# A change to a kernel

A Trainium2 kernel in raw Bass. Each change is traced through the code before it is run; then its result is given, and at the end why.

## The inputs

From the reference program:

~~~python
kernel_name = 'mk_macaron_d2_jaxref_r8_35ed95'
~~~

The reference program's inputs, by name, type and shape:

~~~text
L0_attn_x: float32 [8, 256, 256]
L0_attn_w_qkv: float32 [256, 768]
L0_attn_w_proj: float32 [256, 256]
L0_ffn_w1: float32 [1024, 256]
L0_ffn_b1: float32 [1024]
L0_ffn_w2: float32 [256, 1024]
L0_ffn_b2: float32 [256]
L1_attn_w_qkv: float32 [256, 768]
L1_attn_w_g: float32 [256, 256]
L1_attn_w_proj: float32 [256, 256]
L1_attn_gn_weight: float32 [256]
L1_attn_gn_bias: float32 [256]
L1_ffn_gate_w: float32 [626, 256]
L1_ffn_gate_b: float32 [626]
L1_ffn_vector_pool: float32 [625, 33, 256]
~~~

## The kernel

This version passes the check below. Parts that the changes do not touch are left out, as marked.

~~~python
from contextlib import ExitStack
import concourse.bass as bass
import numpy as np
from concourse import mybir
P = 128
NB, T, D = 8, 256, 256
H, HD = 16, 16
F = 1024
NV, NL, LAYER = 625, 33, 16
KT = D // P
TT = T // P
FT = F // P
NS = NV + 1
NSH = NS // 2
LN_EPS = 1e-5
QUANT_EPS = 1e-8
PAIRS = H // 2
QUADS = H // 4
# ... lines 19 to 27 left out
RMAX = bass.bass_isa.ReduceOp.max
RADD = bass.bass_isa.ReduceOp.add
# ... lines 30 to 37 left out
def constants():
# ... lines 39 to 44 left out
    pair = (head_rows % HD) // 2
    tables[0, 0] = np.cos(angle)[:, pair].T[:, None, None, :]
    tables[0, 1] = np.sin(angle)[:, pair].T[:, None, None, :]
    half = np.arange(0, D, 2, dtype=f)
    grow = ((half + f(0.4 * D)) / f(1.4 * D)).astype(f)
    scale = grow[None, :].astype(np.float64) ** (t[:, None] / f(512.0)).astype(np.float64)
# ... lines 51 to 53 left out
    for tile in range(KT):
        feature = P * tile + head_rows
        g = gamma[feature // HD][:, None]
        for which, sign in ((0, 1.0), (1, -1.0)):
            decay = g ** (sign * (t[None, :].astype(np.float64) - T / 2))
            tables[1, 0, :, which, tile] = (np.cos(angle) * scale)[:, feature // 2].T * decay
            tables[1, 1, :, which, tile] = (np.sin(angle) * scale)[:, feature // 2].T * decay
# ... lines 61 to 67 left out
    minus = np.zeros((P, H, P), np.float16)
    for h in range(H):
        minus[[h, H + h, 2 * H + h], h, :] = -1.0
# ... lines 71 to 73 left out
    return {"c_ident": np.eye(P, dtype=f), "c_tables": tables, "c_pick": pick.reshape(P, -1),
            "c_minus": minus.reshape(P, -1), "c_causal": causal, "c_three": three}
def macaron_kernel(nc, a, out, schedule=SCHEDULE):
    ctx = ExitStack()
    with ctx:
# ... lines 79 to 124 left out
        kstack = part(kst, 0, [NB, PAIRS, 2, T], F16)
        qstack = part(qst, 0, [NB, PAIRS, T], F16)
# ... lines 127 to 140 left out
        minus = part(late, 12288, [H, P], F16)
# ... lines 142 to 148 left out
        oT = part(turned_x, 0, [2, QUADS, T])
# ... lines 150 to 152 left out
        mT = sb("mT", [P, 2, T], BF16)
# ... lines 154 to 171 left out
        def sc(i):
            return small[:, i:i + 1]
        H_SCALE, Y_SCALE, S_SCALE = 0, 1, (2, 3)
        ps = ctx.enter_context(nc.psum_tensor("ps", [P, 8, 512], F32))
        def bank(i, *shape):
            v = ps[:, i, :]
            if not shape:
                return v
            names = "abcd"[:len(shape)]
            return v.rearrange(f"p ({' '.join(names)}) -> p {' '.join(names)}",
                               **{c: s for c, s in zip(names, shape)})
        tr_bank = bank(0, KT, T)
# ... lines 184 to 198 left out
        s_done, max_done, m_step, m_ready, m_turned, mT_ready, st_done, exp_done = (
            sem(n) for n in ("s_done", "max_done", "m_step", "m_ready", "m_turned", "mT_ready", "st_done", "exp_done"))
        vaug_ready, pv_done, o_kept, o_turned, recip_done, normed = (
            sem(n) for n in ("vaug_ready", "pv_done", "o_kept", "o_turned", "recip_done", "normed"))
# ... lines 203 to 210 left out
        from_one = (o_turned, y_done, keep_added, x_ready, picked, normed, hl_done, hh_done, gated, centred)
        def wait(eng, s, value):
            if not (isinstance(value, int) and value <= 0):
                eng.wait_ge(s, value + (1 if s in from_one else 0))
# ... lines 215 to 231 left out
        def following(b):
            return not isinstance(b, int) or b + 1 < NB
        def present(b):
            return not isinstance(b, int) or b < NB
        def preceding(b):
            return not isinstance(b, int) or b >= 1
        def tiles(b):
            return bass.ds(b * TT, TT)
        def tile(b, j):
            return bass.ds(b * TT + j, 1)
# ... lines 242 to 245 left out
        def _(sp):
# ... lines 247 to 256 left out
            for dst, name in ((picks[:].bitcast(F16), "c_pick"),
                              (minus.rearrange("p a b -> p (a b)"), "c_minus"),
                              (three[:], "c_three")):
                sp.dma_start(dst, a[name]).then_inc(in_const, 16)
# ... lines 261 to 290 left out
        def _(pe):
# ... lines 292 to 298 left out
            def ffn(r):
                l, u = NORM_OF["ffn", r], UPDATE_OF["ffn", r]
                def up(b, p):
# ... lines 302 to 304 left out
                    if r == 0 and isinstance(b, int) and b == 0:
                        pe.wait_ge(w1_quantized, 1)
                    for q in range(FT // 2):
                        wait(pe, gelu_done, n * 4 + (q - 3))
                        for f2 in range(2):
                            ft = 2 * q + f2
                            for i, (k, xx) in enumerate((k, xx) for k in range(KT) for xx in (xh, xl)):
                                m = nc.tensor.matmul(bank(1 + q, 2, T)[:, f2, :], w1q[:, k, ft * P:(ft + 1) * P],
                                                     xx[:, p, k, :], start=(i == 0), stop=(i == 2 * KT - 1))
                        m.then_inc(h_done, 1)
                def down(b, p):
                    n = b + r * NB
                    if r == 0 and isinstance(b, int) and b == 0:
                        pe.wait_ge(w2_quantized, 1)
                    wait(pe, x_ready, b + u * NB)
                    for q in range(2):
                        wait(pe, hl_done, n * 2 + (q + 1))
                        for j in range(TT):
                            for ft in range(FT // 2 * q, FT // 2 * (q + 1)):
                                for hx in (hh, hl):
                                    m = nc.tensor.matmul(bank(5 + j)[:, 0:D], hx[:, p, ft, j * P:(j + 1) * P], w2q[:, ft, :],
# ... lines 326 to 328 left out
                def step(b, p, h):
                    if present(b):
                        up(b, p)
                    if following(b):
                        turn(b + (l * NB + 1), 1 - p)
                    if preceding(b):
                        down(b - 1, 1 - p)
                pipeline(pe, step)
            def project(r):
# ... lines 338 to 343 left out
                def heads(b, p):
                    n = b + r * NB
                    wait(pe, xT_ready, b + (l * NB + 1))
                    for i, (w, c0) in enumerate(((wqkv, 0), (wrot, 0), (wqkv, D), (wrot, D))):
                        wait(pe, multiplied, n * 4 + (i - 3))
                        for c in range(KT):
                            for k in range(KT):
                                m = nc.tensor.matmul(bank(1 + i, KT, T)[:, c, :], w[:, k, c0 + c * P:c0 + (c + 1) * P],
                                                     xT[:, p, k, :], start=(k == 0), stop=(k == KT - 1))
                        m.then_inc(projected, 1)
                def tokens(w, c0, m0, p):
                    wait(pe, vg_kept, m0)
                    for j in range(TT):
                        for k in range(KT):
                            m = nc.tensor.matmul(bank(5, TT, D)[:, j, :], xT[:, p, k, j * P:(j + 1) * P],
                                                 w[:, k, c0:c0 + D], start=(k == 0), stop=(k == KT - 1))
                    m.then_inc(vg_done, 1)
                def stacks(b, p):
                    n = b + r * NB
                    wait(pe, rl_ready, n + 1)
                    for s in range(8):
                        which, c, i0 = s // 4, (s // 2) % 2, 2 * (s % 2)
                        wait(pe, stacked_act, n * 8 + (s + 1))
                        if s in (0, 1, 6, 7):
                            wait(pe, stacked_dve, n * 4 + {0: 1, 1: 2, 6: 3, 7: 4}[s])
                        for i in range(2):
                            for lo, src in enumerate((rh, rl)):
                                m = nc.tensor.matmul(bank(6 + s % 2, 2, T)[:, i, :], pick[:, which, lo, i0 + i, :],
                                                     src[:, p, which, c, :], start=(lo == 0), stop=(lo == 1))
                        m.then_inc(picked, 1)
                turn(l * NB, 0)
                def step(b, p, h):
                    if present(b):
                        heads(b, p)
                    if following(b):
                        turn(b + (l * NB + 1), 1 - p)
                    if preceding(b):
                        stacks(b - 1, 1 - p)
                    if present(b):
                        if r == 0:
                            tokens(wqkv, 2 * D, b, p)
                        else:
                            tokens(wqkv, 2 * D, b * 2 + NB, p)
                            tokens(wg, 0, b * 2 + (NB + 1), p)
                pipeline(pe, step)
# ... lines 389 to 398 stand in the diff
                        wait(pe, normed, b * 2 + j)
                    else:
                        wait(pe, centred, b * 2 + j)
                    for q in range(QUADS):
                        m = nc.tensor.transpose(bank(7)[:, q * P:(q + 1) * P], oT[:, p, q, j * P:(j + 1) * P], ident[:])
                    m.then_inc(o_turned, 1)
# ... lines 405 to 417 stand in the diff
                m.then_inc(pv_done, 1)
            def attend():
                def first_scores(b, lo, hi):
                    for s in range(lo, hi):
                        j, pair = s // PAIRS, s % PAIRS
                        wait(pe, max_done, b * 16 + (s - 1))
                        for e in range(2):
                            m = nc.tensor.matmul(bank(s % 2, 2, T)[:, e, :], qstack[:, bass.ds(b, 1), pair, j * P:(j + 1) * P],
                                                 kstack[:, bass.ds(b, 1), pair, e, :], start=True, stop=True)
                        m.then_inc(s_done, 1)
                def turn_max(b, p):
                    wait(pe, m_ready, b + 1)
                    wait(pe, mT_ready, b)
                    wait_apart(pe, normed, b * 2 - 2)
                    for j in range(TT):
# ... lines 433 to 475 stand in the diff
                    for i, (kj, tj) in enumerate(((0, 0), (0, 1), (1, 1))):
                        if i == 0:
                            wait(pe, masked, b * 8 + (2 * q - 2))
                            wait(pe, copied, b * 4 + (q - 1))
                        for g in range(4):
                            pair, e = (4 * q + g) // 2, g % 2
                            m = nc.tensor.matmul(bank(3 * (q % 2) + i, 4, P)[:, g, :],
                                                 kstack[:, bass.ds(b, 1), pair, e, kj * P:(kj + 1) * P],
                                                 qstack[:, bass.ds(b, 1), pair, tj * P:(tj + 1) * P], start=True, stop=True)
                        m.then_inc(rs_done, 1)
                def weigh(b, p, q):
                    wait(pe, masked, b * 8 + (2 * q + 2))
                    wait(pe, copied, b * 4 + (q + 1))
                    values(b, p, q, 1)
                stacks_done(1)
                def step(b, p, h):
                    if present(b):
                        scores_T(b, p, 0)
                        scores_T(b, p, 1)
                        weigh(b, p, 0)
                    if preceding(b):
                        turn_heads(b - 1, 1 - p, 1)
                    if present(b):
                        scores_T(b, p, 2)
                        weigh(b, p, 1)
                        scores_T(b, p, 3)
                        weigh(b, p, 2)
                        weigh(b, p, 3)
                pipeline(pe, step)
            def output(r):
# ... lines 506 to 515 left out
                def step(b, p, h):
                    if following(b):
                        turn_out(b + 1, 1 - p)
                    if present(b):
                        wait(pe, oT_ready, b + (r * NB + 1))
                        wait(pe, x_ready, b + (u * NB - 1))
                        for j in range(TT):
                            for k in range(KT):
                                m = nc.tensor.matmul(bank(1 + p, TT, D)[:, j, :], xT[:, p, k, j * P:(j + 1) * P],
                                                     wproj[:, k, :], start=(k == 0), stop=(k == KT - 1))
                        m.then_inc(out_done, 1)
                pipeline(pe, step)
            def gate(r):
# ... lines 529 to 533 left out
                def step(b, p, h):
                    if present(b):
                        n = b + r * NB
                        wait(pe, xT_ready, b + (l * NB + 1))
                        for j in range(TT):
                            wait(pe, sc_kept, n * 2 + (j - 1))
                            for half in range(2):
                                dst = bank(1 + 2 * j + half)[:, 0:NSH]
                                cols = slice(half * NSH, (half + 1) * NSH)
                                for k in range(KT):
                                    nc.tensor.matmul(dst, xT[:, p, k, j * P:(j + 1) * P], gatew[r][:, k, cols],
                                                     start=(k == 0), stop=False)
                                m = nc.tensor.matmul(dst, three[:], gateb[:, cols], start=False, stop=True)
                            m.then_inc(sc_done, 1)
                            if j == 0 and following(b):
                                turn(b + (l * NB + 1), 1 - p)
# ... lines 550 to 565 left out
        def _(act):
            copy = nc.scalar.activation
            def keep_turned(n, p):
                wait(act, turned, n + 1)
                nc.scalar.activation(xT[:, p], tr_bank, ACT.Copy).then_inc(xT_ready, 1)
            def ffn(r):
                l = NORM_OF["ffn", r]
                def parts(b, p):
                    wait(act, turned, b + (l * NB + 1))
                    nc.scalar.activation(xh[:, p], tr_bank, ACT.Copy, scale=XN_SCALE).then_inc(xT_ready, 1)
                def gelu(b, p):
# ... lines 577 to 579 left out
                    for q in range(FT // 2):
                        wait(act, h_done, n * 4 + (q + 1))
                        for f2 in range(2):
                            ft = 2 * q + f2
                            m = nc.scalar.activation(hf[:, p, ft, :], bank(1 + q, 2, T)[:, f2, :], ACT.Gelu,
                                                     bias=b1s[:, ft:ft + 1], scale=1.0 / XN_SCALE)
                        m.then_inc(gelu_done, 1)
                parts(0, 0)
                def step(b, p, h):
                    if present(b):
                        gelu(b, p)
                    if following(b):
                        parts(b + 1, 1 - p)
                pipeline(act, step)
            def project(r):
# ... lines 595 to 597 left out
                def high(b, p):
# ... lines 599 to 601 left out
                    nc.scalar.activation(rh[:, p], turn1, ACT.Copy).then_inc(rh_ready, 1)
                def stacks(b):
                    n = b + r * NB
                    for s in range(8):
                        which, pair = s // 4, 2 * (s % 4)
                        wait(act, picked, n * 8 + (s + 1))
                        if which == 0:
                            m = nc.scalar.activation(qstack[:, bass.ds(b, 1), pair:pair + 2, :], bank(6 + s % 2, 2, T), ACT.Copy)
                        else:
                            m = nc.scalar.activation(kstack[0:64, bass.ds(b, 1), pair:pair + 2, 0, :],
                                                     bank(6 + s % 2, 2, T)[0:64], ACT.Copy)
                        m.then_inc(stacked_act, 1)
                def keep(dst, func, b, m0):
                    wait(act, vg_done, m0 + 1)
                    nc.scalar.activation(dst[:, tiles(b), :], bank(5, TT, D), func).then_inc(vg_kept, 1)
                keep_turned(l * NB, 0)
                def step(b, p, h):
                    if following(b):
                        keep_turned(b + (l * NB + 1), 1 - p)
                    if preceding(b):
                        stacks(b - 1)
                    if present(b):
                        high(b, p)
                        if r == 0:
                            keep(vout, ACT.Copy, b, b)
                        else:
                            keep(vout, ACT.Copy, b, b * 2 + NB)
                            keep(silug, ACT.Silu, b, b * 2 + (NB + 1))
                pipeline(act, step)
            def keep_heads(b, p, q, r):
                n = b + r * NB
# ... lines 633 to 648 stand in the diff
                                             ACT.Exp, scale=sc(S_SCALE[0])).then_inc(exp_done, 1)
                keep_max(0, 0)
# ... lines 651 to 665 stand in the diff
                    wait(act, rs_done, b * 12 + (3 * q + 2))
                    wait(act, pv_done, b * QUADS + (NB * QUADS + q - 1))
                    nc.scalar.activation(probs[:, q % 2, 0, :, P:T], bank(3 * (q % 2) + 1, 4, P), ACT.Copy).then_inc(copied, 1)
                def step(b, p, h):
                    if present(b):
                        past(b, 0)
                        past(b, 1)
                        keep_heads(b, p, 0, 1)
                        past(b, 2)
                        keep_heads(b, p, 1, 1)
                        past(b, 3)
                        keep_heads(b, p, 2, 1)
                        keep_heads(b, p, 3, 1)
                pipeline(act, step)
            def output(r):
                def keep_out(b, p):
                    wait(act, out_turned, b + (r * NB + 1))
                    nc.scalar.activation(xT[:, p], tr_bank, ACT.Copy).then_inc(oT_ready, 1)
                keep_out(0, 0)
                def step(b, p, h):
                    if following(b):
                        keep_out(b + 1, 1 - p)
                pipeline(act, step)
            def gate(r):
                l = NORM_OF["gate", r]
                def keeping(b, p):
                    wait(act, keep_ready, b + (r * NB + 1))
                    for j in range(TT):
                        xj = x[:, tile(b, j), :]
                        m = nc.scalar.activation(xj, xj, ACT.Identity, bias=kept_shift[:, p, j:j + 1],
                                                 scale=kept_scale[:, p, j:j + 1])
                    m.then_inc(keep_added, 1)
                keep_turned(l * NB, 0)
                def step(b, p, h):
                    if present(b):
                        n = b + r * NB
                        for j in range(TT):
                            wait(act, sc_done, n * 2 + (j + 1))
                            wait(act, top_step, n * 7 + (2 * j - 4))
                            nc.scalar.activation(scores[:, j, :].rearrange("p (a n) -> p a n", a=2),
                                                 ps[:, 1 + 2 * j:3 + 2 * j, 0:NSH], ACT.Copy).then_inc(sc_kept, 1)
                            if j == 0 and following(b):
                                keep_turned(b + (l * NB + 1), 1 - p)
                            if j == 0 and preceding(b):
                                keeping(b - 1, 1 - p)
                    else:
                        keeping(b - 1, 1 - p)
# ... lines 713 to 715 left out
            for raw, over, s, i in ((w1raw, over1, in_w1, 8), (w2raw, over2, in_w2, 9)):
                act.wait_ge(s, 16)
                nc.scalar.activation(over.rearrange("p a b -> p (a b)"), raw.rearrange("p a b -> p (a b)"), ACT.Abs,
                                     accum_out=sc(i)).then_inc(abs_summed, 1)
# ... lines 720 to 733 left out
        def _(dve):
# ... lines 735 to 740 left out
            def power_below(dst, src):
                link(V.tensor_scalar(dst.bitcast(I32), src.bitcast(I32), EXPONENT_BITS, None, ALU.bitwise_and))
            def quantize(raw, over, dst, total, done):
                w = raw.rearrange("p a b -> p (a b)")
                t = over.rearrange("p a b -> p (a b)")
                link(V.tensor_scalar(sc(12), total, 1.0 / (F * D), QUANT_EPS, ALU.mult, ALU.max))
                link(V.tensor_scalar(sc(13), sc(12), 0.5, None, ALU.mult))
                link(V.tensor_scalar(sc(14), sc(12), -0.5, None, ALU.mult))
                link(V.tensor_scalar(t, w, sc(13), None, ALU.is_gt))
                link(V.scalar_tensor_tensor(out=t, in0=w, scalar=sc(14), in1=t, op0=ALU.is_lt, op1=ALU.subtract))
                link(V.tensor_tensor(t, w, t, ALU.add))
                V.tensor_tensor(dst.rearrange("p a b -> p (a b)"), w, t, ALU.subtract).then_inc(done, 1)
            def first_setup():
                dve.wait_ge(in_small, 32)
                link(V.tensor_reduce(sc(10), b1s[:], AX.X, ALU.max, apply_absolute_value=True))
                V.tensor_scalar(b2h[:], b2h[:], 0.5, None, ALU.mult).then_inc(maxed, 1)
                dve.wait_ge(spread, 1)
                link(V.tensor_scalar(sc(15), sc(16), float(D), None, ALU.add))
                power_below(sc(17), sc(15))
                link(V.reciprocal(sc(18), sc(17)))
                link(V.tensor_scalar(sc(H_SCALE), sc(18), GELU_SCALE, None, ALU.mult))
                link(V.tensor_scalar(sc(Y_SCALE), sc(17), 0.5 / GELU_SCALE, None, ALU.mult))
                dve.wait_ge(spread, 2)
                quantize(w1raw, over1, w1q, sc(20), w1_quantized)
            def second_setup():
                dve.wait_ge(spread, 3)
                quantize(w2raw, over2, w2q, sc(21), w2_quantized)
# ... lines 768 to 779 left out
            def attention_setup(r):
                dve.wait_ge((in_att, in_att1)[r], 16 * 4)
                V.tensor_reduce(sc(22), wqkv[:, :, 0:2 * D], AX.XY, ALU.max, apply_absolute_value=True).then_inc(maxed, 1)
# ... lines 783 to 786 left out
                link(V.tensor_scalar(sc(24), sc(23), 1e-30, None, ALU.max))
                power_below(sc(25), sc(24))
                link(V.reciprocal(sc(26), sc(25)))
                link(V.tensor_scalar(sc(27), sc(26), QK_SCALE[r], None, ALU.mult))
                link(V.tensor_scalar(sc(28), sc(25), 1.0 / QK_SCALE[r], None, ALU.mult))
                link(V.scalar_tensor_tensor(out=sc(S_SCALE[r]), in0=sc(28), scalar=HD ** -0.5, in1=sc(28), op0=ALU.mult, op1=ALU.mult))
                t = table[:]
                V.tensor_scalar(t, t, sc(27), None, ALU.mult).then_inc(att_scaled, 1)
            def moments(l, b, p, free=None):
                n = b + l * NB
                if l == 0:
                    if isinstance(b, int) and b == 0:
# ... lines 799 to 823 left out
            def ffn(r):
# ... lines 825 to 829 left out
                def gelu_low(b, p):
                    n = b + r * NB
                    wait(dve, y_done, n - 1)
                    for q in range(2):
                        wait(dve, hh_done, n * 2 + (q + 1))
                        fs = slice(FT // 2 * q, FT // 2 * (q + 1))
                        V.scalar_tensor_tensor(out=hl[:, p, fs, :], in0=hf[:, p, fs, :], scalar=sc(H_SCALE), in1=hh[:, p, fs, :],
                                               op0=ALU.mult, op1=ALU.subtract).then_inc(hl_done, 1)
                def add(b):
# ... lines 839 to 841 left out
                    for j in range(TT):
                        xj = x[:, tile(b, j), :]
                        m = V.scalar_tensor_tensor(out=xj, in0=bank(5 + j)[:, 0:D].unsqueeze(1), scalar=sc(Y_SCALE), in1=xj,
# ... lines 845 to 850 left out
                def step(b, p, h):
                    if following(b):
                        norm(l, b + 1, 1 - p)
                        low(b + 1, 1 - p)
                    if r == 0 and isinstance(b, int) and b == 0:
                        second_setup()
                    if present(b):
                        gelu_low(b, p)
                    if preceding(b):
                        add(b - 1)
                pipeline(dve, step)
            def project(r):
# ... lines 863 to 866 left out
                def multiply(b):
                    n = b + r * NB
                    wait(dve, rl_ready, n)
                    for i, (dst, table) in enumerate(((turn1, 0), (turn2, 1)) * 2):
                        which = i // 2
                        wait(dve, projected, n * 4 + (i + 1))
                        V.tensor_tensor(dst[:, which], bank(1 + i, KT, T), tables[:, table, which], ALU.mult).then_inc(multiplied, 1)
# ... lines 874 to 877 left out
                def stacks(b):
                    n = b + r * NB
                    for s in range(4, 8):
                        pair = 2 * (s % 4)
                        wait(dve, picked, n * 8 + (s + 1))
                        V.tensor_copy(kstack[64:P, bass.ds(b, 1), pair:pair + 2, 1, :], bank(6 + s % 2, 2, T)[64:P]).then_inc(stacked_dve, 1)
                norm(l, 0, 0)
                def step(b, p, h):
                    if following(b):
                        norm(l, b + 1, 1 - p)
                    if present(b):
                        multiply(b)
                    if preceding(b):
                        stacks(b - 1)
                    if present(b):
                        low(b, p)
                pipeline(dve, step)
            def attend():
                def maxima(b, p, lo, hi):
                    for s in range(lo, hi):
                        j, pair = s // PAIRS, s % PAIRS
                        wait(dve, s_done, b * 16 + (s + 1))
                        V.tensor_reduce(mx[:, p, j, 2 * pair:2 * pair + 2], bank(s % 2, 2, T), AX.X, ALU.max).then_inc(max_done, 1)
                def max_parts(b, p):
                    wait(dve, max_done, b * 16 + 16)
                    V.tensor_copy(mparts[:, p, :, 0, :], mx[:, p]).then_inc(m_step, 1)
                    wait(dve, m_step, b * 3 + 1)
                    V.tensor_tensor(mrest, mx[:, p], mparts[:, p, :, 0, :], ALU.subtract).then_inc(m_step, 1)
                    wait(dve, m_step, b * 3 + 2)
# ... lines 907 to 914 stand in the diff
                        wait(dve, recip_done, b * 2 + (j + 1))
                        V.tensor_tensor(vout[:, tile(b, j), :].rearrange("p a (h d) -> p (a h) d", h=H), heads[:, :, 0:HD],
                                        recip.unsqueeze(2).to_broadcast([P, H, HD]), ALU.mult).then_inc(normed, 1)
                maxima(0, 0, 0, 16)
# ... lines 919 to 929 stand in the diff
                def mask(b, q):
                    for i, j in ((0, 0), (2, 1)):
                        wait(dve, rs_done, b * 12 + (3 * q + i + 1))
                        if j == 0:
                            wait(dve, pv_done, b * QUADS + (NB * QUADS + q - 1))
                        V.tensor_tensor(probs[:, q % 2, j, :, 0:P], bank(3 * (q % 2) + i, 4, P),
                                        causal.unsqueeze(1).to_broadcast([P, 4, P]), ALU.mult).then_inc(masked, 1)
                def centre(b):
                    wait(dve, gated, b * 2)
                    for j in range(TT):
                        wait(dve, o_turned, b * 2 + (2 * NB + j + 1))
                        heads = bank(7, H, 32)[:, :, 0:HD]
                        V.tensor_reduce(gsum, heads, AX.X, ALU.add).then_inc(centre_step, 1)
                        wait(dve, centre_step, b * 10 + (5 * j + 1))
                        V.tensor_scalar(gneg, gsum, -1.0 / HD, None, ALU.mult).then_inc(centre_step, 1)
                        wait(dve, centre_step, b * 10 + (5 * j + 2))
                        V.tensor_tensor(yc[:, j], heads, gneg.unsqueeze(2).to_broadcast([P, H, HD]), ALU.add).then_inc(centred, 1)
                        wait(dve, centred, b * 2 + (j + 1))
                        V.tensor_tensor(ysq[:], yc[:, j], yc[:, j], ALU.mult).then_inc(centre_step, 1)
                        wait(dve, centre_step, b * 10 + (5 * j + 3))
                        V.tensor_reduce(gvar, ysq[:], AX.X, ALU.add).then_inc(centre_step, 1)
                        wait(dve, centre_step, b * 10 + (5 * j + 4))
                        V.tensor_scalar(gve[:, j, :], gvar, 1.0 / HD, LN_EPS, ALU.mult, ALU.add).then_inc(centre_step, 1)
                        wait(dve, centre_step, b * 10 + (5 * j + 5))
                def step(b, p, h):
                    if present(b):
                        mask(b, 0)
                        mask(b, 1)
                    if preceding(b):
                        centre(b - 1)
                    if present(b):
                        mask(b, 2)
                        mask(b, 3)
                dve.wait_ge(in_gn, 48)
                pipeline(dve, step)
            def output(r):
                def step(b, p, h):
                    if present(b):
                        wait(dve, out_done, b + (r * NB + 1))
                        xb = x[:, tiles(b), :]
                        V.tensor_tensor(xb, bank(1 + p, TT, D), xb, ALU.add).then_inc(x_ready, 1)
                pipeline(dve, step)
            def gate(r):
# ... lines 973 to 1008 left out
                def step(b, p, h):
                    more = not isinstance(b, int) or b + 2 < NB
                    if present(b):
                        save(b, p)
                        if more:
                            moments(l, b + 2, p, (b + r * NB) * 7 + 1)
                        best(b, p, 0)
                        if more:
                            normalise(l, b + 2, p)
                        best(b, p, 1)
                        choose(b, p)
                    if preceding(b):
                        add(b - 1, 1 - p, h - 1 if p == 0 else h)
# ... lines 1022 to 1040 left out
        def _(pool):
# ... lines 1042 to 1045 left out
            def ffn(r):
                l = NORM_OF["ffn", r]
                def gelu_high(b, p):
                    n = b + r * NB
                    wait(pool, y_done, n - 1)
                    for q in range(2):
                        wait_apart(pool, gelu_done, n * 4 + (2 * q + 2))
                        fs = slice(FT // 2 * q, FT // 2 * (q + 1))
                        G.tensor_scalar(hh[:, p, fs, :], hf[:, p, fs, :], sc(H_SCALE), 1.0, ALU.mult, ALU.mult).then_inc(hh_done, 1)
# ... lines 1055 to 1062 left out
                def step(b, p, h):
                    if following(b):
                        root(b + (l * NB + 1), 1 - p)
                    if r == 0 and isinstance(b, int) and b == 0:
                        late_setup()
                    if present(b):
                        gelu_high(b, p)
                        bias(b)
                pipeline(pool, step)
            def setup():
                pool.wait_ge(maxed, 1)
                G.partition_all_reduce(sc(16), sc(10), P, RMAX).then_inc(spread, 1)
                for i in range(2):
                    pool.wait_ge(abs_summed, i + 1)
                    G.partition_all_reduce(sc(20 + i), sc(8 + i), P, RADD).then_inc(spread, 1)
            def late_setup():
                G.memset(vaug[:].rearrange("p a b c d -> p (a b c d)"), 1.0).then_inc(zeroed, 1)
                G.memset(mT[:].rearrange("p a b -> p (a b)"), 0.0)
# ... lines 1081 to 1084 left out
            def spread_max(r):
                pool.wait_ge(maxed, 2 + r)
                G.partition_all_reduce(sc(23), sc(22), P, RMAX).then_inc(spread, 1)
            def project(r):
                l = NORM_OF["project", r]
                root(l * NB, 0)
                def step(b, p, h):
                    if following(b):
                        root(b + (l * NB + 1), 1 - p)
                    if present(b):
                        n = b + r * NB
                        wait(pool, multiplied, n * 4 + 4)
                        G.tensor_tensor(turn1, turn1, turn2, ALU.add).then_inc(roped, 1)
                pipeline(pool, step)
            def augment(b, p, r):
                n = b + r * NB
                wait(pool, pv_done, n * QUADS - QUADS)
# ... lines 1102 to 1104 left out
            def attend():
                augment(0, 0, 0)
                def step(b, p, h):
                    if following(b):
                        augment(b + 1, 1 - p, 0)
                pipeline(pool, step)
            def retain():
# ... lines 1112 to 1127 left out
                def step(b, p, h):
                    if following(b):
                        augment(b + 1, 1 - p, 1)
                    if preceding(b):
                        gating(b - 1)
                pipeline(pool, step)
            def output(r):
# ... lines 1135 to 1142 left out
                wait(pool, o_turned, 2 * (r * NB + NB - 1))
                fetch(0, 0)
                def step(b, p, h):
                    if following(b):
                        fetch(b + 1, 1 - p)
                pipeline(pool, step)
            def gate(r):
                l, u = NORM_OF["gate", r], UPDATE_OF["gate", r]
                def gather(b, p):
# ... lines 1152 to 1154 left out
                    for j in range(TT):
                        G.indirect_dma_start(out=repl[:, p, j, :], out_offset=None, in_=a["rows"],
                                             in_offset=bass.IndirectOffsetOnAxis(ap=safe[:, p, j, :], axis=0)).then_inc(gathered[p], 16)
                root(l * NB, 0)
                root(l * NB + 1, 1)
                def step(b, p, h):
                    if not isinstance(b, int) or b + 2 < NB:
                        root(b + (l * NB + 2), p)
                    if present(b):
                        gather(b, p)
# ... lines 1165 to 1203 left out
~~~

## The check

Each version is built for the chip and then run in the instruction-level simulator with its race detector on. The run must end, and the outputs must be finite and agree with the reference within bounds. A version can fail by a data race, a semaphore race, a deadlock, NaN or inf, wrong values, a read of memory that it has not written, or a refusal by the build. The simulator fills memory that was never written with NaN and refuses most reads of bytes that still belong to an earlier tile. The race detector takes semaphore waits and drains, with what follows from them, as order. Queue order serves between TensorE's matmuls and transposes, except in the row-tile case below; on another engine it does not order a compute instruction's write after an earlier compute instruction's read, whatever the distance. It also counts as data races, when nothing orders them, two engines on one PSUM bank and 32-partition quadrant, reads included; two matmuls from different row tiles of one tiling mode into one bank and quadrant; and two Pool instructions in which different Q7 cores both read or both write the same 16 partitions, the cores being counted from each operand's start partition. A wait on an engine's compute instruction covers its earlier compute instructions. Most reads of SBUF or PSUM bytes last written under another tensor's name are refused, padding included.

## Change 1, to the kernel above

~~~diff
--- before.py
+++ after.py
@@ -389,10 +389,10 @@
             def stacks_done(r):
                 pe.wait_ge(stacked_act, 8 * NB * (r + 1) + 2)
                 pe.wait_ge(stacked_dve, 4 * NB * (r + 1) + 2)
-            def turn_heads(b, p, r):
+            def turn_heads(b, p, r, tile_of=range(TT)):
                 n = b + r * NB
                 wait(pe, o_kept, n * QUADS + QUADS)
-                for j in range(TT):
+                for j in tile_of:
                     if r == 0:
                         if j == 0:
                             wait(pe, mT_ready, b + 2 if following(b) else NB)
@@ -405,13 +405,14 @@
             def values(b, p, q, r):
                 n = b + r * NB
                 wait(pe, vaug_ready, n + 1)
-                wait(pe, o_kept, n * QUADS + q)
+                wait(pe, o_kept, n * QUADS + (q - 1))
                 for j in range(TT):
                     if r == 0:
                         wait(pe, exp_done, b * 8 + (2 * q + j + 1))
                     for g in range(4):
                         h = 4 * q + g
-                        cols = slice(0, T) if r == 0 or j == 0 else slice(P, T)
+                        c0 = T * (q % 2)
+                        cols = slice(c0, c0 + T) if r == 0 or j == 0 else slice(c0 + P, c0 + T)
                         rhs = probs[:, q % 2, j, g, 0:(T if r == 0 or j == 0 else P)]
                         m = nc.tensor.matmul(bank(6)[32 * g:32 * g + 32, cols], vaug[:, p, j, h, :], rhs,
                                              start=(j == 0), stop=(j == TT - 1), tile_position=(0, 32 * g))
@@ -433,43 +434,49 @@
                         m = nc.tensor.transpose(bank(7)[0:3 * H, :].bitcast(BF16)[:, j * P:(j + 1) * P],
                                                 mparts[:, p, j, :, :].rearrange("q a h -> q (a h)"), identb[:])
                     m.then_inc(m_turned, 1)
-                def scores_T(b, p, q):
-                    if q == 0:
+                def scores_T(b, p, q, j):
+                    if q == 0 and j == 0:
                         wait(pe, mT_ready, b + 1)
-                    for j in range(TT):
-                        wait(pe, exp_done, b * 8 + (2 * q + j - 1))
-                        for g in range(4):
-                            pair, e = (4 * q + g) // 2, g % 2
-                            dst = bank(2 + 2 * j + g // 2, 2, T)[:, g % 2, :]
-                            nc.tensor.matmul(dst, kstack[:, bass.ds(b, 1), pair, e, j * P:(j + 1) * P],
-                                             qstack[:, bass.ds(b, 1), pair, :], start=True, stop=False)
-                            m = nc.tensor.matmul(dst, minus[:, 4 * q + g, :], mT[:, p, :], start=False, stop=True)
-                        m.then_inc(st_done, 1)
+                    wait(pe, exp_done, b * 8 + (2 * q + j - 1))
+                    for g in range(4):
+                        pair, e = (4 * q + g) // 2, g % 2
+                        dst = bank(2 + 2 * j + g // 2, 2, T)[:, g % 2, :]
+                        nc.tensor.matmul(dst, kstack[:, bass.ds(b, 1), pair, e, j * P:(j + 1) * P],
+                                         qstack[:, bass.ds(b, 1), pair, :], start=True, stop=False)
+                        m = nc.tensor.matmul(dst, minus[:, 4 * q + g, :], mT[:, p, :], start=False, stop=True)
+                    m.then_inc(st_done, 1)
                 stacks_done(0)
                 first_scores(0, 0, 16)
                 turn_max(0, 0)
-                def step(b, p, h):
-                    more = following(b)
-                    if present(b):
-                        scores_T(b, p, 0)
-                        if more:
-                            first_scores(b + 1, 0, 6)
-                        scores_T(b, p, 1)
+                ahead = (0, 3, 6, 8, 11, 14, 16, 16, 16)
+                def step(b, p, h):
+                    def unit(u):
+                        scores_T(b, p, u // 2, u % 2)
+                        if following(b):
+                            first_scores(b + 1, ahead[u], ahead[u + 1])
+                    if present(b):
+                        unit(0)
+                    if preceding(b):
+                        values(b - 1, 1 - p, 3, 0)
+                    if present(b):
+                        unit(1)
+                        unit(2)
+                    if preceding(b):
+                        turn_heads(b - 1, 1 - p, 0, (0,))
+                    if present(b):
                         values(b, p, 0, 0)
-                    if preceding(b):
-                        turn_heads(b - 1, 1 - p, 0)
-                    if present(b):
-                        if more:
-                            first_scores(b + 1, 6, 11)
-                        scores_T(b, p, 2)
+                        unit(3)
+                        unit(4)
+                    if preceding(b):
+                        turn_heads(b - 1, 1 - p, 0, (1,))
+                    if present(b):
                         values(b, p, 1, 0)
-                        if more:
-                            first_scores(b + 1, 11, 16)
-                        scores_T(b, p, 3)
+                        unit(5)
+                        unit(6)
                         values(b, p, 2, 0)
-                        values(b, p, 3, 0)
-                        if more:
+                        if following(b):
                             turn_max(b + 1, 1 - p)
+                        unit(7)
                 pipeline(pe, step)
             def retain():
                 def scores_T(b, p, q):
@@ -633,16 +640,16 @@
                 wait(act, pv_done, n * QUADS + (q + 1))
                 wait(act, o_turned, n * 2 - 2)
                 if r == 0:
-                    m = nc.scalar.activation(oT[:, p, q, :], bank(6)[:, 0:T], ACT.Copy)
+                    m = nc.scalar.activation(oT[:, p, q, :], bank(6, 2, T)[:, q % 2, :], ACT.Copy)
                 else:
-                    m = nc.scalar.activation(oT[:, p, q, :], bank(6)[:, 0:T], ACT.Copy, scale=sc(S_SCALE[1]))
+                    m = nc.scalar.activation(oT[:, p, q, :], bank(6, 2, T)[:, q % 2, :], ACT.Copy, scale=sc(S_SCALE[1]))
                 m.then_inc(o_kept, 1)
             def attend():
                 def keep_max(b, p):
                     wait(act, m_turned, b + 1)
                     nc.scalar.activation(mT[0:3 * H, p, :], bank(7)[0:3 * H, :].bitcast(BF16)[:, 0:T], ACT.Copy).then_inc(mT_ready, 1)
-                def exps(b, q):
-                    for j in range(TT):
+                def exps(b, q, tile_of=range(TT)):
+                    for j in tile_of:
                         wait(act, st_done, b * 8 + (2 * q + j + 1))
                         wait(act, pv_done, b * QUADS + (q - 1))
                         nc.scalar.activation(probs[:, q % 2, j], ps[:, 2 + 2 * j:4 + 2 * j, :].rearrange("p a (b n) -> p (a b) n", b=2),
@@ -651,15 +658,19 @@
                 def step(b, p, h):
                     if present(b):
                         exps(b, 0)
+                    if preceding(b):
+                        keep_heads(b - 1, 1 - p, 3, 0)
+                    if present(b):
                         exps(b, 1)
                         keep_heads(b, p, 0, 0)
                         exps(b, 2)
                         keep_heads(b, p, 1, 0)
-                        exps(b, 3)
+                        exps(b, 3, (0,))
                         keep_heads(b, p, 2, 0)
-                        keep_heads(b, p, 3, 0)
                     if following(b):
                         keep_max(b + 1, 1 - p)
+                    if present(b):
+                        exps(b, 3, (1,))
                 pipeline(act, step)
             def retain():
                 def past(b, q):
@@ -907,8 +918,8 @@
                     V.tensor_copy(mparts[:, p, :, 1, :], mrest).then_inc(m_step, 1)
                     wait(dve, m_step, b * 3 + 3)
                     V.tensor_tensor(mparts[:, p, :, 2, :], mrest, mparts[:, p, :, 1, :], ALU.subtract).then_inc(m_ready, 1)
-                def divide(b):
-                    for j in range(TT):
+                def divide(b, tile_of):
+                    for j in tile_of:
                         wait(dve, o_turned, b * 2 + (j + 1))
                         heads = bank(7, H, 32)
                         V.reciprocal(recip.unsqueeze(2), heads[:, :, HD:HD + 1]).then_inc(recip_done, 1)
@@ -919,11 +930,15 @@
                 max_parts(0, 0)
                 def step(b, p, h):
                     if following(b):
-                        maxima(b + 1, 1 - p, 0, 6)
-                    if preceding(b):
-                        divide(b - 1)
-                    if following(b):
-                        maxima(b + 1, 1 - p, 6, 16)
+                        maxima(b + 1, 1 - p, 0, 8)
+                    if preceding(b):
+                        divide(b - 1, (0,))
+                    if following(b):
+                        maxima(b + 1, 1 - p, 8, 14)
+                    if preceding(b):
+                        divide(b - 1, (1,))
+                    if following(b):
+                        maxima(b + 1, 1 - p, 14, 16)
                         max_parts(b + 1, 1 - p)
                 pipeline(dve, step)
             def retain():
~~~

### Trace

1. Hunks in order.
- `turn_heads` gains `tile_of`; bank 7, `o_turned`.
- `values`: the `o_kept` wait drops from `n*QUADS + q` to `n*QUADS + (q - 1)`. Output columns in bank 6 become `c0 = T*(q % 2)` onward, so even q uses columns 0..255 and odd q uses 256..511.
- PE `attend`: `scores_T` takes one j. The step becomes units 0..7 with `ahead = (0,3,6,8,11,14,16,16,16)`. `values(b-1,...,3,0)` moves into the next step and `turn_heads` is split in two.
- `keep_heads` reads `bank(6, 2, T)[:, q % 2, :]`; `exps` gains `tile_of`.
- ACT `attend` step: `keep_heads(b-1,3)` comes after `exps(b,0)`, and `exps(b,3)` is split around `keep_heads(b,2)` and `keep_max(b+1)`.
- DVE: `divide` takes tiles; maxima are split 0..8, 8..14, 14..16.

2. Shapes in bank 6. `bank(6, 2, T)` covers 2*256 = 512 fp32, one 2 KiB bank. For q=1 in retention, j=0 writes columns 256..511 and j=1 writes 384..511 with a 128-column rhs. The ACT read takes 256..511 for q=1 and 0..255 for q=2, which matches the writes. Operands are fp32 PSUM and stay legal.

3. Do the `start=True` matmuls in the other half damage a sum? By the Trainium skill's PSUM page, a first matmul clears written bits over the whole bank in the written quadrants, but not data. `values(b,p,0)` finishes both j before `values(b,p,1)` starts on the same queue, so no group is open then. Each g lies in its own quadrant. The sums are sound.

4. Who orders PE writes of bank 6 against ACT reads of bank 6? Attend, b=0, n=0:
- PE: unit(0), unit(1), unit(2), `values(0)`, unit(3), unit(4), `values(1)`, unit(5), unit(6), `values(2)`, then turn_max and unit(7).
- ACT: exps(0) raises `exp_done` to 2, exps(1) to 4, `keep_heads(0)` waits `pv_done` 1 and raises `o_kept` to 1, exps(2) raises `exp_done` to 6, `keep_heads(1)` follows.

`values(1)` waits `o_kept` >= 0, which `wait` skips because value <= 0. It waits `exp_done` 2*1+0+1 = 3 and then 4. Both counts come from exps(1), which stands before `keep_heads(0)` on ACT. So neither covers the read of columns 0..255.

5. Could another PE wait before `values(1)` carry that order? unit(3) waits `exp_done` 2+1-1 = 2 and unit(4) waits 4+0-1 = 3. `first_scores(1, ...)` waits `max_done`, raised by DVE reductions; their printed waits are on `s_done`, from PE, so no ACT `o_kept` event enters. `vaug_ready` comes from Pool's augment, whose printed wait is on `pv_done`; its omitted lines precede values(0) in any case for this n. `turn_heads` is guarded by `preceding(b)` and absent at b=0. `keep_heads(0)` itself needs `pv_done` 1 from the end of `values(0)` and stands after exps(1) on ACT, so these `exp_done` counts cannot cover it. No path leads from the ACT read to the PE write.

6. Are disjoint columns enough? `values(1)` writes bank 6 in quadrants 0..3 at columns 256..511, while `keep_heads(0)` reads all 128 partitions of bank 6 at columns 0..255. The Trainium skill's PSUM page states that two engines on the same bank and quadrant collide at disjoint columns too, and the check counts this as a race. The removed order was exactly `o_kept` >= 1 before `values(1)`.

7. A middle trip, b=3, q=2: `values(2)` waits `o_kept` 13, meaning `keep_heads(3,0)`, and `exp_done` 24+5 and 24+6, from exps(3,2). ACT places `keep_heads(3,1)` after exps(3,2), so again unordered. For q=3 in the next step, `values(b-1,3)` waits `o_kept` 4(b-1)+2. Its `exp_done` 8(b-1)+8 comes from `exps(b-1,3,(1,))`, which now stands after `keep_heads(b-1,2)`. That one is covered by ACT's earlier completion.

8. Retention, n=8: `weigh(b,p,1)` waits `copied` 4b+2 from `past(b,1)`, before `keep_heads(b,0)`. `o_kept` is n*4+0. The same overlap exists there, met later.

9. Could a deadlock stop the run first? PE issues first_scores up to s=7 by unit(2); DVE does maxima 0..8 and then `divide(b-1,(0,))`, fed by the turn after unit(2). unit(3) and unit(4) reach s=13, DVE maxima reach 14, then divide tile 1 is fed after unit(4). unit(5) reaches 16, and max_parts follows. `turn_max(b+1)` precedes unit(7), and ACT's `keep_max(b+1)` precedes `exps(b,3,(1,))`, which needs unit(7); unit(7) waits only `exp_done` 8b+6. `exps(b,1)` waits `pv_done` 4b, from `values(b-1,3)` issued after unit(0), which itself waits `exp_done` 8b-1. No cycle.

10. Other reuse: `augment(b+1)` waits `pv_done` 4b, so the moved `values(b-1,3)` has finished with its `vaug` slot. probs slot 1 is guarded by the same count.

11. Ranking: the unordered bank 6 pair of PE write and ACT read is certain at b=0, q=1 of attend, and arithmetic and progress look sound. The forecast is a PSUM bank conflict reported as a data race.

Verdict before the run: it fails with a data race (chance of passing: 4 in 100).

### Result

The version failed with a data race.

~~~text
PsumBankConflict: PSUM bank conflict (core 0): PE WRITE(ps) and the earlier Activation READ(ps) both use PSUM bank 6, partitions 0-31, and nothing orders them: the earlier instruction is Activation instruction #168 and engine PE is only synchronized with Activation instructions through #166.
Prior Instruction I-5236 : ACT Activation wait:S[pv_done]>=1 out=[dt.float32@turned_x_set:[[2048, 128], [1, 256]]] in=[dt.float32@ps_set+3072:[[4096, 128], [1, 256]], 0, 1, 0] func=ActivationFunctionType.Copy  update:S[o_kept]++1
Current Instruction I-1019 :  PE Matmult wait:S[exp_done]>=3 out=[dt.float32@ps_set+3328:[[4096, 32], [1, 256]]] in=[dt.float32@work_set+2048:[[4096, 128], [1, 256]], dt.float32@vaug_set+128:[[2048, 128], [1, 32]]] start_tensor_calc=True stop_tensor_calc=False tile_size=(128, 32) tile_position=(0, 0) 
~~~

## Trying a fix

Steps 4 to 6 found it: PE I-1019, `values(1)`, waits `exp_done` 3, while Activation I-5236 (#168), `keep_heads(0)`, reads bank 6; PE knows Activation through #166. The repair is to restore `o_kept` per quad. Banks 0-5 and 7 are busy, so another bank would not do.

~~~diff
--- before.py
+++ after.py
@@ -406,5 +406,5 @@
                 n = b + r * NB
                 wait(pe, vaug_ready, n + 1)
-                wait(pe, o_kept, n * QUADS + (q - 1))
+                wait(pe, o_kept, n * QUADS + q)
                 for j in range(TT):
                     if r == 0:
~~~

Each `values` now waits for the previous quad's `keep_heads`, in attend and retention alike, so every read of bank 6 precedes the next write. The new risk is a deadlock. `keep_heads(b, 1)` needs only `exps(b, 2)`, fed by units 4 and 5 before `values(b, 2)`; quad 3 needs `keep_heads(b, 2)`, which precedes `keep_max`. No cycle appears. A hidden fault in the moved divisions or left-out lines remains the smaller risk. Chance of passing: 90 in 100.

The patched version stopped with an error in the simulator.

~~~text
ValueError: sem-ge-reg wait on semaphore #158 (o_turned) compares with register Activation_tmp_5288 = -1, which the hardware reads as unsigned 4294967295. A wait value must be between 0 and 2147483647.
~~~

### A second try, on top of the first

The first fault is gone from the report; the run now stops on another one that it hid. Activation's register for `o_turned` (semaphore #158) holds -1. `keep_heads` waits `n * 2 - 2`, and `wait` adds 1 because `o_turned` is in `from_one`. The moved line `keep_heads(b - 1, 1 - p, 3, 0)` with n = b - 1 gives 2b - 3, so -1 at b = 1. There b is likely a loop register, since the skip in `wait` takes only a Python integer. A repair must avoid the negative comparison but keep the order before `oT[:, p]` is overwritten. Quad 0 of the same n already waits the same count earlier on Activation, so waiting there alone suffices. The other moved waits, `pv_done` 4b, `vaug_ready` b, `o_kept` 4b - 1 and `exp_done` 8b - 1 and 8b, stay positive at b = 1.

~~~diff
--- before.py
+++ after.py
@@ -639,5 +639,6 @@
                 n = b + r * NB
                 wait(act, pv_done, n * QUADS + (q + 1))
-                wait(act, o_turned, n * 2 - 2)
+                if q == 0:
+                    wait(act, o_turned, n * 2 - 2)
                 if r == 0:
                     m = nc.scalar.activation(oT[:, p, q, :], bank(6, 2, T)[:, q % 2, :], ACT.Copy)
~~~

Quad 0 waits with n = b, so its compared count is 2b - 1, which is 1 at b = 1; at an integer b = 0 the wait is skipped. Quads 1 to 3 follow on the same engine, whose knowledge of the earlier turns persists into the next step. The removed waits could only repeat that order. A further fault in the later batches, not yet reached by the run, is the remaining risk and looks small. Chance of passing: 90 in 100.

The patched version passed the check.

The run confirms that both faults are gone under the check; the patched version was not run on a chip. The patch cures them: each `values` follows the read before it, and no wait is emitted with a negative count. It keeps the halves and units but gives up the overlap of `values` with the previous quad's `keep_heads`. The first try's "needs only `exps(b, 2)`" is false: `keep_heads(b, 1)` also waits `pv_done` 4b + 2. Dropping the `o_turned` wait for q = 3 alone would serve too.

## Why change 1 failed

The rule that decides the first fault is the check's: two engines on one PSUM bank and 32-partition quadrant need order, whatever the columns. Before the change, `wait(pe, o_kept, n * QUADS + q)` in `values` gave it.

The second fault has its own rule: a wait value must lie between 0 and 2147483647. Before the change, `keep_heads` took only the step's own b, so `n * 2 - 2` plus the 1 for `from_one` was never negative where the wait was emitted. That b is an integer at 0 and a register at 1 rests on `pipeline`, whose lines are left out; the message shows only the register that holds -1.

A chip could be harmed too. The Trainium skill's PSUM page reports that a TensorE write and a ScalarE read overlapping in time on one bank and quadrant raise `PSUM_COLLISION` even at disjoint columns, and that colliding reads mostly return wrong data. How often this kernel would overlap them has not been measured.

The trace in hindsight. The forecast was right about the reported failure, and steps 4 to 6 decided it. One claim is false: step 7 calls `values(b-1,3)` covered by `exp_done` 8(b-1)+8. Only its j=1 matmuls wait for that. The first write, at j=0, waits `exp_done` 8(b-1)+7, from `exps(b-1,3,(0,))`, which stands before `keep_heads(b-1,2)` on ACT. While batch b is present, unit(0) orders that read through `mT_ready` b+1, raised by `keep_max(b)` after it. After the last batch there is no such unit, so `values(7,3)` has the same unordered pair, a further overlap that the step missed.

Step 5 touches left-out lines of `augment`; the message settles that doubt, since PE was synchronized no further than the Activation instruction it names. The further overlaps in step 7 (b=3, `o_kept` 13 against `keep_heads(3,1)`) and step 8 (retention) recount correctly but are not run alone; the patched version has neither, because the restored wait covers both calls.

Step 9's claim of no cycle is consistent with the patched version, which keeps the same unit order. Step 11's view that arithmetic and progress look sound was wrong: no step recounted the `o_turned` wait of the moved `keep_heads(b - 1, 1 - p, 3, 0)`, and the first try's run stopped there.

To carry over. When a change double-buffers inside one PSUM bank and loosens the wait on the reader, check bank and quadrant rather than columns: a TensorE write to one half still needs order after a ScalarE read of the other. When it also moves a call into the next step, recount every wait in that call at the first batch, since b - 1 can make a count negative.
